# A change to a kernel

A Trainium2 kernel in raw Bass. Each change is traced through the code before it is run; then its result is given, and at the end why.

## The inputs

From the reference program:

~~~python
kernel_name = 'mk_seq_preln_d1_jaxref_r8_549cf1'
_drawn_inputs = setup_inputs
def setup_inputs(seed: int=0):
    np.random.seed(seed)
    _w = jnp.asarray
    def _L0_attn_setup():
        import jax, jax.numpy as jnp
        import numpy as np
        EPS = 1e-05
        HEADS = 16
        DIM_HEAD = 64
        SCALE = DIM_HEAD ** (-0.5)
        def _layernorm(x, g, b):
            mu = jnp.mean(x, axis=-1, keepdims=True)
            var = jnp.var(x, axis=-1, keepdims=True)
            return (x - mu) * jax.lax.rsqrt(var + EPS) * g + b
        key = jax.random.key(seed)
        ks = jax.random.split(key, 4)
        b, n, dim = (2, 256, 128)
        inner = HEADS * DIM_HEAD
        x = jax.random.normal(ks[0], (b, n, dim), dtype=jnp.float32)
        Wq = jax.random.normal(ks[1], (dim, inner), dtype=jnp.float32) * dim ** (-0.5)
        Wkv = jax.random.normal(ks[2], (dim, 2 * DIM_HEAD), dtype=jnp.float32) * dim ** (-0.5)
        Wo = jax.random.normal(ks[3], (inner, dim), dtype=jnp.float32) * inner ** (-0.5)
        return {'x': x, 'ln1_g': jnp.ones((dim,), jnp.float32), 'ln1_b': jnp.zeros((dim,), jnp.float32), 'Wq': Wq, 'Wkv': Wkv, 'Wo': Wo, 'ln2_g': jnp.ones((dim,), jnp.float32), 'ln2_b': jnp.zeros((dim,), jnp.float32)}
    _L0_attn_in = _L0_attn_setup()
    def _L0_ffn_setup():
        import jax, jax.numpy as jnp
        import numpy as np
        H = 128
        F = 512
        E = 8
        TOP_K = 2
        B, S = (1, 256)
        key = jax.random.key(seed)
        k0, k1, k2, k3 = jax.random.split(key, 4)
        hidden_states = jax.random.normal(k0, (B, S, H), dtype=jnp.float32)
        gate_w = jax.random.normal(k1, (E, H), dtype=jnp.float32) * 0.02
        gate_up_w = jax.random.normal(k2, (E, 2 * F, H), dtype=jnp.float32) * 0.02
        down_w = jax.random.normal(k3, (E, H, F), dtype=jnp.float32) * 0.02
        return {'hidden_states': hidden_states, 'gate_w': gate_w, 'gate_up_w': gate_up_w, 'down_w': down_w}
    _L0_ffn_in = _L0_ffn_setup()
    _d = {'L0_attn_x': _L0_attn_in['x'], 'L0_attn_ln1_g': _L0_attn_in['ln1_g'], 'L0_attn_ln1_b': _L0_attn_in['ln1_b'], 'L0_attn_Wq': _L0_attn_in['Wq'], 'L0_attn_Wkv': _L0_attn_in['Wkv'], 'L0_attn_Wo': _L0_attn_in['Wo'], 'L0_attn_ln2_g': _L0_attn_in['ln2_g'], 'L0_attn_ln2_b': _L0_attn_in['ln2_b'], 'L0_ffn_gate_w': _L0_ffn_in['gate_w'], 'L0_ffn_gate_up_w': _L0_ffn_in['gate_up_w'], 'L0_ffn_down_w': _L0_ffn_in['down_w']}
    _x0 = _d['L0_attn_x']
    _d['L0_attn_x'] = jax.random.normal(jax.random.fold_in(jax.random.key(seed), 1), (4, 512, 128), dtype=_x0.dtype)
    del _x0
    return _d
def setup_inputs(seed=0):
    import zlib
    import numpy as np
    out = dict(_drawn_inputs(seed))
    spreads = {'L0_attn_ln1_g': (1.0, 0.2),
     'L0_attn_ln1_b': (0.0, 0.1),
     'L0_attn_ln2_g': (1.0, 0.2),
     'L0_attn_ln2_b': (0.0, 0.1)}
    factors = {'L0_ffn_gate_w': 8.0, 'L0_ffn_gate_up_w': 8.0, 'L0_ffn_down_w': 8.0}
    for name, (base, spread) in spreads.items():
        noise = np.random.default_rng([zlib.crc32(name.encode()), seed]).standard_normal(out[name].shape)
        drawn = base * np.exp(spread * noise) if base else spread * noise
        out[name] = jnp.asarray(drawn.astype(out[name].dtype))
    for name, factor in factors.items():
        out[name] = (out[name] * factor).astype(out[name].dtype)
    return out
~~~

## The kernel

This version passes the check below. Parts that the changes do not touch are left out, as marked.

~~~python
from contextlib import ExitStack
import concourse.bass as bass
from concourse import mybir
F32 = mybir.dt.float32
F32R = mybir.dt.float32r
U32 = mybir.dt.uint32
ALU = mybir.AluOpType
ACT = mybir.ActivationFunctionType
AX_X = mybir.AxisListType.X
P = 128
HEADS = 16
DH = 64
EPS = 1e-5
UH = 8
UP = UH // 2
JT = 4
TOP_K = 2
# ... lines 18 to 22 left out
def attention_schedule(units):
# ... lines 24 to 27 left out
    for n, kind in enumerate(IN_STEPS):
        place(FIRST_V_AT if kind in ("V", "VC") else -1000 + n, 4, kind, 0, 0)
        for b in range(1, units // 2):
            place(2 * slots * (b - 1) + IN_AT[n] + (LATER if b == 1 else 0), 4, kind, b, 0)
    for b in range(units // 2 - 1):
        at, lag = (AFTER_AT, 2) if b < units // 2 - 2 else (LATE_AFTER_AT, 0.25)
        for n, kind in enumerate(AFTER_STEPS):
# ... lines 35 to 37 left out
    for pair in range(units * UP):
        u, p = divmod(pair, UP)
        at = (-30, -11, *FIRST_Q_AT)[pair] if pair < 4 else 8 * pair - 19 - lead
# ... lines 41 to 52 left out
    for u in range(units):
        after = slots * (u + 1)
# ... lines 55 to 62 left out
        else:
            for c, at in enumerate(LAST_SUM_AT):
                place(after + at, 6, "SUM", u, c)
# ... lines 66 to 71 left out
AFTER_AT = (29, 30, 33, 45, 51, 52, 54, 54, 55, 57, 58, 60, 61, 63, 65, 67, 69, 84, 88, 92, 95)
LATE_AFTER_AT = (29, 30, 33, 40, 45, 47, 48, 48, 49, 50, 52, 53, 54, 54.5, 55, 55, 56, 58, 59, 60, 61)
# ... lines 74 to 82 left out
FIRST_Q_AT = (-3, 3)
# ... lines 84 to 88 left out
BUSY = {"start": 20, "K": 8, "MAX": 5, "V": 3, "rows": 1}
# ... lines 90 to 92 left out
SLOT = P
ROW = P + 2
NOWHERE = 1 << 20
LIST_TILES = (9, 8)
FIRST_TILES = sum(LIST_TILES)
# ... lines 98 to 101 left out
AFTER_STEPS = ("YT", "YSTAT", "YADD", "XSTAT", "XNORM", "X3T", "LOGIT", "CHOOSE0", "CHOOSE1", "CHOOSE2",
               "CHOOSE3", "CHOOSE4", "CHOOSE5", "CHOOSE6", "CHOOSE7", "RANK", "PLACE", "LIST0", "LIST1", "LIST2", "LIST3")
def kernel_body(nc, x, ln1_g, ln1_b, wq, wkv, wo, ln2_g, ln2_b, gate_wT, gate_upT, downT,
                              eye, head_rows, sum_rows, low_parts, lower, out):
    NB, S, D = x.shape
    T = NB * S
    TPB = S // P
    E = gate_wT.shape[1]
    F = gate_upT.shape[2] // 2
    FC = F // P
    UNITS = NB * HEADS // UH
    PAIRS = HEADS // 2
    SCALE = float(DH) ** -0.5
    assert D == P and S == 4 * P and JT == TPB and UNITS == 2 * NB
    x_t = x.rearrange("b (p t) d -> b p t d", t=TPB)
    out_t = out.rearrange("b (p t) d -> b p t d", t=TPB)
    sorted_rows = nc.dram_tensor("sorted_rows", [(E + 1) * T, ROW], F32).ap()
    parts = nc.dram_tensor("parts", [TOP_K * T, P], F32).ap()
    NT = (TOP_K * T + E * (SLOT - 1)) // SLOT
    REST = NT - FIRST_TILES
    JS = T // SLOT
# ... lines 123 to 128 stand in the diff
    first_heads = [head for head, _ in shift_heads]
    last_unit = UNITS - 1
    with ExitStack() as whole:
        def sb(stack, name, shape, dt=F32):
            return stack.enter_context(nc.sbuf_tensor(name, shape, dt))
        def ps(stack, name, shape):
# ... lines 135 to 145 left out
        x1 = sb(whole, "x1", [P, NB * TPB, P])
        yT = sb(whole, "yT", [P, S])
# ... lines 148 to 150 left out
        xr = sb(whole, "xr", [P, TOP_K, TPB, ROW])
        ids = sb(whole, "ids", [P, NB, TOP_K, TPB], U32)
        before = sb(whole, "before", [P, P])
        ones = sb(whole, "ones", [P, P])
        bases = sb(whole, "bases", [P, E])
        steps_of = sb(whole, "steps_of", [P, E, JS])
        places = sb(whole, "places", [P, REST])
# ... lines 158 to 160 left out
        tri = sb(whole, "tri", [P, E, E])
# ... lines 162 to 164 left out
        cmp = sb(whole, "cmp", [P, TPB, E, E])
# ... lines 166 to 168 left out
        pick = sb(whole, "pick", [P, TOP_K, TPB, E])
        upto = sb(whole, "upto", [P, TPB + 1, E])
        rank = sb(whole, "rank", [P, TPB, E])
        of_pick = sb(whole, "of_pick", [P, TOP_K, TPB, E])
        share = sb(whole, "share", [P, TOP_K, TPB])
        place_f = sb(whole, "place_f", [P, TOP_K, TPB])
        place_i = sb(whole, "place_i", [P, TOP_K, TPB], U32)
        more = sb(whole, "more", [P, E])
        more_upto = sb(whole, "more_upto", [P, E])
# ... lines 178 to 188 stand in the diff
        sumsel = sb(whole, "sumsel", [P, 3, 32])
        headsel = sb(whole, "headsel", [P, UP, P], F32R)
        sums = sb(whole, "sums", [P, S])
        spread = sb(whole, "spread", [P, SPREAD])
        rinv = sb(whole, "rinv", [P, SPREAD])
        halves = sb(whole, "halves", [P, 2, SPREAD], F32R)
        rhl = sb(whole, "rhl", [P, S], F32R)
        raw = sb(whole, "raw", [P, RAW_SLOTS, S])
        ao = sb(whole, "ao", [P, 2, S])
        wof = sb(whole, "wof", [P, PAIRS, P])
        q_ps = ps(whole, "q_ps", [P, S])
        pv_ps = ps(whole, "pv_ps", [P, S])
        sum_ps = ps(whole, "sum_ps", [P, S])
        y_ps = ps(whole, "y_ps", [P, S])
        assert (NB - 1) % 2 == 1 and E == EXPERTS and S % SLOT == 0
        half_set = sem("half_set")
        idle_set = sem("idle_set")
        x1_in = [sem(f"x1_in{b}") for b in range(NB)]
# ... lines 207 to 233 left out
        tiles_ready = sem("tiles_ready")
        w_in = [sem(f"w_in{e}") for e in range(E)]
        down_mm = sem("down_mm")
        xs_in = [sem(f"xs_in{k}") for k in range(FIRST_TILES)] + [sem(f"xs_pair{n}") for n in range((REST + 1) // 2)]
        def tile_in(k):
            return k if k < FIRST_TILES else FIRST_TILES + (k - FIRST_TILES) // 2
        def tiles_with(k):
            return sum(tile_in(n) == tile_in(k) for n in range(NT))
        count = {"dve": 0, "pool": 0, "ln": 0, "ln_pool": 0, "ln_dve": 0}
        def link(dve, ins):
            ins.then_inc(dve_own, 1)
            count["dve"] += 1
            dve.wait_ge(dve_own, count["dve"])
        def link_pool(pool, ins):
            ins.then_inc(pool_own, 1)
            count["pool"] += 1
            pool.wait_ge(pool_own, count["pool"])
        norm_of = {"STAT0": xn_ready, "YSTAT": y_normed, "XSTAT": x3_ready}
        applied = [(norm_of[kind], b + 2 if kind == "STAT0" else b + 1) for kind, b, _ in
                   [*steps, *((kind, LB, 0) for kind in AFTER_STEPS)] if kind in norm_of]
        def ln_moments(dve, tile):
            if count["ln_dve"]:
                dve.wait_ge(ln_rstd, count["ln_dve"])
# ... lines 257 to 263 left out
        def ln_rsqrt(pool, twice=False):
            scale, add = (1.0 + EPS, EPS * EPS) if twice else (1.0, EPS)
            count["ln_pool"] += 1
            pool.wait_ge(ln_stats, count["ln_pool"])
            if count["ln_pool"] >= 2:
                pool.wait_ge(*applied[count["ln_pool"] - 2])
# ... lines 270 to 272 left out
            nc.gpsimd.tensor_tensor(offset[:, :], neg_mean[:, :], rstd[:, :], ALU.mult).then_inc(ln_rstd, 1)
        def ln_apply(act, dst, src, tiles=range(TPB)):
            count["ln"] += 1
            act.wait_ge(ln_rstd, count["ln"])
# ... lines 277 to 314 left out
        def after_scalar(act, kind, b, bank):
# ... lines 316 to 323 left out
            if kind == "XNORM":
                if b >= 1:
                    act.wait_ge(x3_turned, b)
                    act.wait_ge(x3_copied, b)
                    act.wait_ge(rows_sent, 16 * TOP_K * TPB * b)
                ln_apply(act, xr[:, 0, :, 0:P], x1[:, b * TPB:(b + 1) * TPB, :]).then_inc(x3_ready, 1)
            if kind == "X3T":
                act.wait_ge(x3_turned, b + 1)
                nc.scalar.activation(x3T[:, :], bank[:, :], ACT.Copy).then_inc(x3T_ready, 1)
# ... lines 333 to 337 left out
        def add_offset(pool, b):
            tiles = x1[:, b * TPB:(b + 1) * TPB, :]
            pool.wait_ge(xn_ready, b + 2)
            pool.wait_ge(consts2_in, 64)
            nc.gpsimd.tensor_tensor(tiles, tiles, b2[:, :].unsqueeze(1).broadcast_to([P, TPB, P]),
                                    ALU.add).then_inc(x1_offset, 1)
        def after_gpsimd(pool, kind, b):
            if kind in ("YSTAT", "XSTAT"):
                if b == LB:
                    count["ln_pool"] += 1
                    pool.wait_ge(ln_stats, count["ln_pool"])
# ... lines 349 to 351 left out
            if kind == "YADD" and b < LB:
                pool.wait_ge(y_normed, b + 1)
                pool.wait_ge(x1_offset, b + 1)
                tiles = x1[:, b * TPB:(b + 1) * TPB, :]
                link_pool(pool, nc.gpsimd.tensor_tensor(z[:, :, :], z[:, :, :],
                                                        g2[:, :].unsqueeze(1).broadcast_to([P, TPB, P]), ALU.mult))
                nc.gpsimd.tensor_tensor(tiles, tiles, z[:, :, :], ALU.add).then_inc(y_added, 1)
            if kind == "PLACE":
                if b == 0:
                    pool.wait_ge(rows_filled, 16 * FILLS)
                else:
                    pool.wait_ge(rows_sent, 16 * TOP_K * TPB * b)
# ... lines 364 to 372 left out
        def last_norms(dve, kind, tiles, bank):
            def moments_of(tile):
# ... lines 375 to 380 left out
                nc.vector.tensor_scalar(var_eps[:, :], moments[:, :, 1], EPS, None, ALU.add).then_inc(ln_stats, 1)
                count["ln_dve"] += 1
                link(dve, nc.vector.tensor_scalar(neg_mean[:, :], moments[:, :, 0], -1.0, None, ALU.mult))
            if kind == "YSTAT":
                dve.wait_ge(x3_ready, LB)
                dve.wait_ge(y_added, LB)
                dve.wait_ge(y_turned, NB)
# ... lines 388 to 393 left out
            if kind == "YADD":
                dve.wait_ge(z_ready, NB)
                dve.wait_ge(ln_rstd, count["ln_dve"])
                dve.wait_ge(x1_offset, NB)
# ... lines 398 to 403 left out
            if kind == "XNORM":
                dve.wait_ge(x3_turned, LB)
                dve.wait_ge(x3_copied, LB)
                dve.wait_ge(rows_sent, 16 * TOP_K * TPB * LB)
                dve.wait_ge(ln_rstd, count["ln_dve"])
# ... lines 409 to 412 left out
        def after_vector(dve, kind, b, bank):
            tiles = x1[:, b * TPB:(b + 1) * TPB, :]
            if b == LB:
                last_norms(dve, kind, tiles, bank)
# ... lines 417 to 419 left out
            elif kind == "XSTAT":
                dve.wait_ge(y_added, b + 1)
                ln_moments(dve, tiles)
            if kind == "CHOOSE0":
                logits = bank[:, 0:TPB * E].rearrange("p (t e) -> p t e", e=E)
                dve.wait_ge(logit_mm, b + 1)
                link(dve, nc.vector.tensor_reduce(most[:, :], logits, AX_X, ALU.max))
                nc.vector.tensor_tensor(pr[:, :, :], logits, most[:, :].unsqueeze(2).broadcast_to([P, TPB, E]),
                                        ALU.subtract).then_inc(logit_less, 1)
            if kind == "CHOOSE1":
                dve.wait_ge(prob_exp, b + 1)
                link(dve, nc.vector.tensor_reduce(most[:, :], pr[:, :, :], AX_X, ALU.add))
                link(dve, nc.vector.reciprocal(over[:, :], most[:, :]))
                link(dve, nc.vector.tensor_tensor(pr[:, :, :], pr[:, :, :],
                                                  over[:, :].unsqueeze(2).broadcast_to([P, TPB, E]), ALU.mult))
            if kind == "CHOOSE2":
                other = pr[:, :, :].unsqueeze(2).broadcast_to([P, TPB, E, E])
                this = pr[:, :, :].unsqueeze(3).broadcast_to([P, TPB, E, E])
                nc.vector.tensor_tensor(cmp[:, :, :, :], other, this, ALU.is_gt)
                link(dve, nc.vector.tensor_tensor(eqs[:, :, :, :], other, this, ALU.is_equal))
                link(dve, nc.vector.tensor_tensor(eqs[:, :, :, :], eqs[:, :, :, :],
                                                  tri[:, :, :].unsqueeze(1).broadcast_to([P, TPB, E, E]), ALU.mult))
            if kind == "CHOOSE3":
                link(dve, nc.vector.tensor_tensor(cmp[:, :, :, :], cmp[:, :, :, :], eqs[:, :, :, :], ALU.add))
                link(dve, nc.vector.tensor_reduce(cnt[:, :, :], cmp[:, :, :, :], AX_X, ALU.add))
            if kind == "CHOOSE4":
                if b >= 1:
                    dve.wait_ge(rank_mm, b)
                nc.vector.tensor_scalar(picked[:, :, :], cnt[:, :, :], TOP_K - 0.5, None, ALU.is_lt)
                for n in range(TOP_K):
                    last = nc.vector.tensor_scalar(pick[:, n, :, :], cnt[:, :, :], float(n), None, ALU.is_equal)
# ... lines 451 to 455 left out
                for t in range(TPB):
                    last = nc.vector.tensor_tensor(upto[:, t + 1, :], upto[:, t, :], picked[:, t, :], ALU.add)
# ... lines 458 to 460 left out
            if kind == "CHOOSE5":
                link(dve, nc.vector.tensor_tensor(of_pick[:, :, :, :], pick[:, :, :, :],
                                                  pr[:, :, :].unsqueeze(1).broadcast_to([P, TOP_K, TPB, E]), ALU.mult))
            if kind == "CHOOSE6":
                link(dve, nc.vector.tensor_reduce(share[:, :, :], of_pick[:, :, :, :], AX_X, ALU.add))
                link(dve, nc.vector.tensor_tensor(most[:, :], share[:, 0, :], share[:, 1, :], ALU.add))
            if kind == "CHOOSE7":
                link(dve, nc.vector.reciprocal(over[:, :], most[:, :]))
                nc.vector.tensor_tensor(xr[:, :, :, P], share[:, :, :],
                                        over[:, :].unsqueeze(1).broadcast_to([P, TOP_K, TPB]), ALU.mult)
            if kind == "PLACE":
                dve.wait_ge(rank_mm, b + 1)
                if b == 0:
                    dve.wait_ge(consts_set, 1)
                counted = nc.vector.tensor_tensor(rank[:, :, :], bank[:, 0:TPB * E].rearrange("p (t e) -> p t e", e=E),
                                                  bases[:, :].unsqueeze(1).broadcast_to([P, TPB, E]), ALU.add)
                if b >= LB - 2:
                    link(dve, counted)
                    counted = nc.vector.scalar_tensor_tensor(
# ... lines 480 to 485 stand in the diff
                                                  rank[:, :, :].unsqueeze(1).broadcast_to([P, TOP_K, TPB, E]),
# ... lines 487 to 498 stand in the diff
                if n:
                    link(dve, nc.vector.tensor_tensor(more[:, :], more[:, :], begun[:, 0:E], ALU.subtract))
# ... lines 501 to 537 stand in the diff
        def load_gate_up(sp, e):
            sp.dma_start(raw_w[:, e * 2 * F:(e + 1) * 2 * F], gate_upT[e]).then_inc(w_in[e], 16)
        def load_rows(sp, k, dst):
            at = sp.value_load(tile_at[0:1, 1, k:k + 1], min_val=0, max_val=(E + 1) * T - SLOT)
            sp.dma_start(dst, sorted_rows[bass.ds(at, SLOT), :]).then_inc(xs_in[tile_in(k)], 16)
        names = """wkv_in wq_in wo_in ones_set wkv_split wq_split headsel_set
# ... lines 544 to 557 left out
        def sums_done(eng, heads):
            eng.wait_ge(head_sum, sum(h < heads for h in gpsimd_heads))
            if any(h < heads for h in vector_heads):
                eng.wait_ge(vec_sum, sum(h < heads for h in vector_heads))
        def tail_vector(dve, kind, u, a):
            if kind == "RECIP":
# ... lines 564 to 568 left out
                nc.vector.tensor_tensor(halves[:, 1, :], rinv[:, :], halves[:, 0, :].bitcast(F32),
                                        ALU.subtract).then_inc(recip_done, 1)
            if kind == "NORM":
# ... lines 572 to 576 left out
                nc.vector.tensor_tensor(ao[:, k % 2, :], sum_ps[:, :], raw[:, k % RAW_SLOTS, :],
                                        ALU.mult).then_inc(ao_ready, 1)
        def tail_sync(sp, kind, u):
            if kind == "SPREAD":
# ... lines 581 to 583 left out
                for half in range(2):
                    sp.dma_start(spread[half * P // 2:(half + 1) * P // 2, :],
                                 sums[half:P:32, :]).then_inc(spread_in, 16)
# ... lines 587 to 595 left out
        def tail_scalar(act, kind, u, a):
            if kind == "SUMS":
# ... lines 598 to 600 left out
                nc.scalar.activation(sums[:, :], sum_ps[:, :], ACT.Copy).then_inc(sums_copied, 1)
# ... lines 602 to 607 left out
            if kind == "OUT" and (u * UP + a) % PAIRS == PAIRS - 1:
# ... lines 609 to 614 left out
                nc.scalar.activation(yT[:, :], y_ps[:, :], ACT.Copy).then_inc(y_ready, 1)
# ... lines 616 to 649 left out
        with ExitStack() as att:
# ... lines 651 to 681 left out
            def rows_came(eng, n):
                eng.wait_ge(mrow_in[n % 2], 16 * sum(heads // 2 for _, heads in shift_heads[n % 2:n + 1:2]))
# ... lines 684 to 687 left out
            def _(sp):
                sp.dma_start(x1[:, 0:TPB, :], x_t[0]).then_inc(x1_in[0], 16)
# ... lines 690 to 698 left out
                for half in range(2):
                    for part in range(2):
                        row = part * LOW_ROW + half * UH // 2
                        sp.dma_start(hs_raw[row:row + UH // 2, :, :],
                                     head_rows[half + 2 * part:P:32, :, :]).then_inc(hs_in, 16)
                for b in range(1, NB):
                    sp.dma_start(x1[:, b * TPB:(b + 1) * TPB, :], x_t[b]).then_inc(x1_in[b], 16)
# ... lines 706 to 708 left out
                for kind, u, a in steps:
                    tail_sync(sp, kind, u)
                    if kind == "SHIFT":
# ... lines 712 to 715 left out
                        for h in range(0, heads, 2):
                            slot = (head + h) % Q_SLOTS
                            first = (head % 4 + h) * JT
                            sp.dma_start(q_hm[DH:DH + 1, slot:slot + 2, :].bitcast(F32),
                                         mrow[first:first + 2 * JT, u % 2, :].bitcast(F32)).then_inc(mrow_in[u % 2], 16)
# ... lines 721 to 729 left out
                sp.wait_ge(tiles_ready, 1)
                sp.wait_ge(rows_sent, 16 * TOP_K * TPB * (LB - 1))
# ... lines 732 to 734 left out
            def _(pool):
# ... lines 736 to 738 left out
                def split(raw_ap, high, low, done):
                    link_pool(pool, nc.gpsimd.tensor_scalar(high, raw_ap, 1.0, 1.0, ALU.mult, ALU.mult))
                    nc.gpsimd.tensor_tensor(low, raw_ap, high.bitcast(F32), ALU.subtract).then_inc(done, 1)
# ... lines 742 to 756 left out
                for kind, u, a in steps:
# ... lines 758 to 767 left out
                    if kind == "Q":
# ... lines 769 to 771 left out
                        nc.gpsimd.tensor_scalar(q_hm[0:DH, slots, :], q_hl[0:DH, slots, :].bitcast(F32),
                                                1.0, 1.0, ALU.mult, ALU.mult).then_inc(q_top, 1)
                        if k == 0:
# ... lines 775 to 777 left out
                            for part in range(2):
                                held = slice(part * LOW_ROW, part * LOW_ROW + UH)
                                nc.gpsimd.tensor_scalar(headsel[held, :, :], hs_raw[held, :, :], 1.0, 1.0, ALU.mult,
                                                        ALU.mult).then_inc(headsel_set, 1)
                                pool.wait_ge(headsel_set, part + 1)
                            set_constants(pool)
                    if kind == "EXP" and a % JT == JT - 1:
                        head = u * UH + a // JT
                        if not vector_sums(head):
# ... lines 787 to 790 left out
                            nc.gpsimd.tensor_tensor(fold[:, :, :], prob[:, head % 4, 0:2, :],
                                                    prob[:, head % 4, 2:4, :], ALU.add).then_inc(prob_folded, 1)
# ... lines 793 to 795 left out
                            nc.gpsimd.tensor_tensor(psums[:, head % SUM_SLOTS, :], fold[:, 0, :], fold[:, 1, :],
                                                    ALU.add).then_inc(head_sum, 1)
                    if kind == "XL" and u >= 1:
                        pool.wait_ge(xh_ready, u + 1)
                        nc.gpsimd.tensor_tensor(xl[:, u % 2, :], xnT[:, :], xh[:, u % 2, :].bitcast(F32),
                                                ALU.subtract).then_inc(xl_ready, 1)
# ... lines 802 to 808 left out
            def _(dve):
                nc.vector.memset(kly[DH:DH + 1, :, :].bitcast(F32), 1.0).then_inc(ones_set, 1)
                link(dve, nc.vector.memset(less_max[:, :, :].bitcast(F32), 0.0))
                for kind, u, a in steps:
# ... lines 813 to 822 left out
                    if kind == "XT":
# ... lines 824 to 829 left out
                        nc.vector.tensor_scalar(xnT[:, :], q_ps[:, :], gcol[:, :], bcol[:, :], ALU.mult,
                                                ALU.add).then_inc(xnT_sb, 1)
                    if kind == "XL" and b == 0:
                        dve.wait_ge(xh_ready, 1)
                        nc.vector.tensor_tensor(xl[:, 0, :], xnT[:, :], xh[:, 0, :].bitcast(F32),
                                                ALU.subtract).then_inc(xl_ready, 1)
                    if kind == "KL":
                        dve.wait_ge(kh_ready, b + 1)
                        nc.vector.tensor_tensor(kly[0:DH, b % 2, :], k_bank(b)[0:DH, :],
                                                khh[0:DH, b % 2, :].bitcast(F32),
                                                ALU.subtract).then_inc(kl_ready, 1)
                    if kind == "QLO":
                        for hd in range(2):
                            h = 2 * (u * UP + a) + hd
                            dve.wait_ge(q_hi, h + 1)
                            nc.vector.tensor_tensor(q_hl[DH:P, h % Q_SLOTS, :], q_ps[DH * hd:DH * hd + DH, :],
                                                    q_hl[0:DH, h % Q_SLOTS, :].bitcast(F32),
                                                    ALU.subtract).then_inc(q_lo, 1)
# ... lines 848 to 934 left out
            def _(pe):
# ... lines 936 to 951 left out
                for kind, u, a in steps:
# ... lines 953 to 985 left out
                    if kind == "MAX":
# ... lines 987 to 990 left out
                        if 2 <= k < 12:
                            keep_busy(BUSY["rows"])
# ... lines 993 to 996 left out
                    if kind == "EXP":
# ... lines 998 to 1010 left out
                        keys = slice(jt * P, (jt + 1) * P)
# ... lines 1012 to 1032 left out
                    if (kind, u, a) == ("SUM", last_unit, 1):
                        pe.wait_ge(tiles_ready, 1)
# ... lines 1035 to 1039 left out
        with ExitStack() as moe:
# ... lines 1041 to 1044 left out
            EOW = 16
            xs_first = sb(moe, "xs_first", [P, FIRST_TILES - EARLY_ROWS, ROW])
# ... lines 1047 to 1051 left out
            ht = sb(moe, "ht", [P, 2, F])
            spare = sb(moe, "spare", [P, 1])
            xs_rest = psums[:, :, :].rearrange("p k c -> p (k c)")[:, 0:REST * ROW].rearrange("p (k c) -> p k c", c=ROW)
            eow = raw[:, :, :].rearrange("p k c -> p (k c)")[:, 0:EOW * P].rearrange("p (k c) -> p k c", c=P)
            part_in = raw_w[:, 0:NB * TOP_K * S].rearrange("p (b n t d) -> p b n t d", b=NB, n=TOP_K, t=TPB)
            gate_ps = ps(moe, "gate_ps", [P, 2, F])
# ... lines 1058 to 1064 stand in the diff
                    return xs_early[:, k, :]
                return xs_first[:, k - EARLY_ROWS, :] if k < FIRST_TILES else xs_rest[:, k - FIRST_TILES, :]
            names = """wh_ready wd_in xt_mm xeh_ready xel_ready gate_mm up_mm gelu_done ha_ready ht_mm ht_ready
                eow_ready out_ready out_sent wl_ready wl_pool""".split()
            (wh_ready, wd_in, xt_mm, xeh_ready, xel_ready, gate_mm, up_mm, gelu_done, ha_ready, ht_mm, ht_ready,
             eow_ready, out_ready, out_sent, wl_ready, wl_pool) = [sem(n) for n in names]
            parts_sent = [sem(f"parts_sent{n}") for n in range(EOW)]
            parts_in = [sem(f"parts_in{b}") for b in range(NB)]
            BETWEEN = {"YT": 3, "YSTAT": 3, "YADD": 4, "XSTAT": 4, "XNORM": 5, "X3T": 6, "LOGIT": 6, "CHOOSE0": 6, "CHOOSE1": 7,
                       "CHOOSE2": 7, "CHOOSE3": 8, "CHOOSE4": 8, "RANK": 9, "CHOOSE5": 9,
                       "CHOOSE6": 9, "CHOOSE7": 9, "PLACE": 9, "LIST0": 10, "LIST1": 11,
                       "LIST2": 11, "LIST3": 12}
            SEND_AT = 9
            ROW_SENDS = range(SEND_AT, SEND_AT + TOP_K * TPB * 2 // 3 + 1)
            assert SEND_AT >= BETWEEN["PLACE"] and EOW >= TOP_K * TPB + 4
# ... lines 1080 to 1082 left out
            def results_due(k):
                due = 0
                for turn in range(3, k + 1):
# ... lines 1086 to 1090 left out
                    due = min(due + step, turn - 2, NT)
                return due
            VECTOR_LOW = 3
            def low_gate_up(eng, e, done):
                eng.wait_ge(wh_ready, e + 1)
                cols = slice(e * GU, (e + 1) * GU)
                eng.tensor_tensor(wl[:, cols], raw_w[:, cols], wh[:, cols].bitcast(F32), ALU.subtract).then_inc(done, 1)
            def low_gate_up_pieces(pool, e):
                pool.wait_ge(wh_ready, e + 1)
                for n in range(2):
                    cols = slice(e * GU + n * F, e * GU + (n + 1) * F)
                    nc.gpsimd.tensor_tensor(wl[:, cols], raw_w[:, cols], wh[:, cols].bitcast(F32),
                                            ALU.subtract).then_inc(wl_pool, 1)
# ... lines 1104 to 1109 stand in the diff
                def load_down(e):
                    sp.dma_start(wd[:, e * DN:(e + 1) * DN].rearrange("p (c n) -> p c n", n=P),
                                 downT[e].rearrange("(c p) n -> p c n", p=P)).then_inc(wd_in, 16)
                tail_sync(sp, "SPREAD", last_unit)
                for k in range(EARLY_ROWS, LIST_TILES[0]):
                    if k == EARLY_ROWS + 1:
                        tail_sync(sp, "GATHER", last_unit)
                    if k - EARLY_ROWS < E // 2:
                        load_down(2 * (k - EARLY_ROWS))
                        load_down(2 * (k - EARLY_ROWS) + 1)
                    load_rows(sp, k, rows(k))
                for n, batches in ((1, NB - 1), (2, NB)):
                    first = sum(LIST_TILES[:n])
                    sp.wait_ge(tiles_ready, n + 1)
# ... lines 1124 to 1139 stand in the diff
                    pool.wait_ge(eow_ready, k + 1)
                    nc.gpsimd.indirect_dma_start(
                        out=parts, out_offset=bass.IndirectOffsetOnAxis(ap=rows(k)[:, P + 1:P + 2].bitcast(U32), axis=0),
                        in_=eow[:, k % EOW, :], in_offset=None, bounds_check=TOP_K * T - 1,
                        oob_is_err=False).then_inc(parts_sent[k % EOW], 16)
                for i in range(EARLY_SENDS, TOP_K * TPB):
# ... lines 1146 to 1149 left out
                for k in range(OPEN, NT + 3):
                    pool.wait_ge(eow_ready, k - 2)
                    for kind in between(k):
                        after_gpsimd(pool, kind, LB)
                    if k in ROW_SENDS:
                        for i in range((3 * (k - SEND_AT) + 1) // 2, min((3 * (k - SEND_AT) + 4) // 2, TOP_K * TPB)):
# ... lines 1156 to 1159 left out
            def _(dve):
                def x_low(k):
# ... lines 1162 to 1164 left out
                    nc.vector.tensor_tensor(xel[:, k % 2, :], xt_ps[:, :], xeh[:, k % 2, :].bitcast(F32),
                                            ALU.subtract).then_inc(xel_ready, 1)
                def hidden(k):
                    dve.wait_ge(gelu_done, k + 1)
                    dve.wait_ge(up_mm, k + 1)
                    if k >= 2:
                        dve.wait_ge(ht_mm, k - 1)
                    nc.vector.tensor_tensor(ha[:, k % 2, :], up_ps[:, k % 2, :], gl[:, k % 2, :],
                                            ALU.mult).then_inc(ha_ready, 1)
                def weigh(k):
# ... lines 1175 to 1182 stand in the diff
                low_gate_up(dve, 1, wl_ready)
                tail_vector(dve, "NORM", last_unit, 0)
                low_gate_up(dve, 2, wl_ready)
                tail_vector(dve, "NORM", last_unit, 1)
                hidden(1)
                tail_vector(dve, "NORM", last_unit, 2)
                tail_vector(dve, "NORM", last_unit, 3)
                hidden(2)
                for k in range(OPEN, NT + 3):
                    weigh(k - 3)
                    if RAW_TILES <= k + 1 < NT:
                        x_low(k + 1)
                    if k < NT:
# ... lines 1196 to 1206 stand in the diff
                    gate_up = slice(e * GU, (e + 1) * GU)
                    act.wait_ge(w_in[e], 16)
                    nc.scalar.activation(wh[:, gate_up], raw_w[:, gate_up], ACT.Copy).then_inc(wh_ready, 1)
                def x_high(k):
                    act.wait_ge(xt_mm, k + 1)
                    if k >= 2:
# ... lines 1213 to 1220 left out
                def take_turned(k):
# ... lines 1222 to 1224 left out
                    nc.scalar.activation(ht[:, k % 2, :], ht_ps[:, :], ACT.Copy).then_inc(ht_ready, 1)
# ... lines 1226 to 1245 left out
                for k in range(OPEN, NT + 3):
                    if k + 1 < NT:
                        x_high(k + 1)
                    if k < NT:
                        gelu(k)
                    if 0 <= k - 1 < NT:
# ... lines 1252 to 1257 stand in the diff
                    if k == 0:
                        pe.wait_ge(raw_ready, UNITS * UP)
                    elif k <= RAW_TILES:
                        pe.wait_ge(xeh_ready, k)
                    else:
                        pe.wait_ge(xel_ready, k - RAW_TILES)
                    pe.wait_ge(xs_in[tile_in(k)], 16 * tiles_with(k))
                    nc.tensor.transpose(xt_ps[:, :], rows(k)[:, 0:P], ident[:, :]).then_inc(xt_mm, 1)
                def weights(k, of_each, first, width):
                    return bass.ds(tile_expert[k] * of_each + first, width)
                def times(dst, k, first):
                    cols = weights(k, GU, first, F)
# ... lines 1270 to 1274 left out
                def turn_hidden(k):
                    pe.wait_ge(ha_ready, k + 1)
                    if k >= 1:
                        pe.wait_ge(ht_ready, k)
                    for c in range(FC):
                        part = slice(c * P, (c + 1) * P)
                        last = nc.tensor.transpose(ht_ps[:, part], ha[:, k % 2, part], ident[:, :])
                    last.then_inc(ht_mm, 1)
# ... lines 1283 to 1293 stand in the diff
                    if kind in ("X3T", "LOGIT", "RANK"):
                        pe.wait_ge(*after_bank_read({"X3T": "YT", "LOGIT": "X3T", "RANK": "LOGIT"}[kind], LB))
                    after_tensor(pe, kind, LB, bank)
                def gate(k):
                    if k < RAW_TILES:
                        pe.wait_ge(xeh_ready, k + 1)
# ... lines 1300 to 1338 left out
                for k in range(OPEN, NT + 2):
                    if k + 1 < NT:
                        turn_in(k + 1)
                    if k < NT:
                        if k in (LIST_TILES[0], FIRST_TILES):
                            pe.wait_ge(tiles_ready, 2 if k < FIRST_TILES else 3)
# ... lines 1345 to 1353 left out
                    if 0 <= k - 1 < NT:
# ... lines 1355 to 1370 left out
    for rest in (0, 2):
# ... lines 1372 to 1401 left out
~~~

## The check

Each version is built for the chip and then run in the instruction-level simulator with its race detector on. The run must end, and the outputs must be finite and agree with the reference within bounds. A version can fail by a data race, a semaphore race, a deadlock, NaN or inf, wrong values, a read of memory that it has not written, or a refusal by the build. The simulator fills memory that was never written with NaN and refuses most reads of bytes that still belong to an earlier tile. The race detector takes semaphore waits and drains, with what follows from them, as order. Queue order serves between TensorE's matmuls and transposes, except in the row-tile case below; on another engine it does not order a compute instruction's write after an earlier compute instruction's read, whatever the distance. It also counts as data races, when nothing orders them, two engines on one PSUM bank and 32-partition quadrant, reads included; two matmuls from different row tiles of one tiling mode into one bank and quadrant; and two Pool instructions in which different Q7 cores both read or both write the same 16 partitions, the cores being counted from each operand's start partition. A wait on an engine's compute instruction covers its earlier compute instructions. Most reads of SBUF or PSUM bytes last written under another tensor's name are refused, padding included.

## Change 1, to the kernel above

~~~diff
--- before.py
+++ after.py
@@ -123,6 +123,7 @@
     for count, batches in ((LIST_TILES[0], NB - 2), (FIRST_TILES, NB - 1)):
         assert count * SLOT < TOP_K * batches * S - E * (SLOT - 1) + SLOT
     LB = NB - 1
+    OLD_TILES = TOP_K * LB * S // SLOT + E - 1
     FILLS = (E + 1) * T // S
     steps = attention_schedule(UNITS)
     shift_heads = shifts(UNITS)
@@ -178,11 +179,17 @@
         begun = sb(whole, "begun", [P, E + 1])
         turned_from = sb(whole, "turned_from", [P, E])
         taken = sb(whole, "taken", [P, E])
-        passed = sb(whole, "passed", [P, REST, E])
+        passed = sb(whole, "passed", [P, REST, 2 * E])
         tile_e = sb(whole, "tile_e", [P, REST])
         tile_j = sb(whole, "tile_j", [P, REST])
         tile_at = sb(whole, "tile_at", [P, 2, NT], U32)
         steps_more = sb(whole, "steps_more", [P, E, JS])
+        steps_old = sb(whole, "steps_old", [P, E, JS])
+        lengths = sb(whole, "lengths", [P, 2 * E])
+        ends = sb(whole, "ends", [P, 2 * E])
+        starts = sb(whole, "starts", [P, 2 * E + 1])
+        jumps = sb(whole, "jumps", [P, 2 * E])
+        second = sb(whole, "second", [P, REST])
         raw_w = sb(whole, "raw_w", [P, E * 2 * F])
         xs_early = sb(whole, "xs_early", [P, EARLY_ROWS, ROW])
         psums = sb(whole, "psums", [P, SUM_SLOTS, S])
@@ -480,6 +487,12 @@
                         out=steps_more[:, :, :], in0=steps_of[:, :, :], scalar=float(SLOT - 1 if b < LB else 0),
                         in1=bank[:, TPB * E:(TPB + 1) * E].unsqueeze(2).broadcast_to([P, E, JS]), op0=ALU.add,
                         op1=ALU.is_lt)
+                if b == LB - 1:
+                    link(dve, counted)
+                    counted = nc.vector.scalar_tensor_tensor(
+                        out=steps_old[:, :, :], in0=steps_of[:, :, :], scalar=0.0,
+                        in1=bank[:, TPB * E:(TPB + 1) * E].unsqueeze(2).broadcast_to([P, E, JS]), op0=ALU.add,
+                        op1=ALU.is_lt)
                 counted.then_inc(rank_read, 1)
                 dve.wait_ge(rank_read, b + 1)
                 link(dve, nc.vector.tensor_tensor(of_pick[:, :, :, :], pick[:, :, :, :],
@@ -487,12 +500,13 @@
                                                   ALU.mult))
                 link(dve, nc.vector.tensor_reduce(place_f[:, :, :], of_pick[:, :, :, :], AX_X, ALU.add))
                 nc.vector.tensor_copy(place_i[:, :, :], place_f[:, :, :]).then_inc(place_ready, 1)
-            if kind in ("LIST0", "LIST1", "LIST2", "LIST3") and b >= LB - 2:
+            if kind in ("LIST0", "LIST1", "LIST2", "LIST3") and LB - 2 <= b < LB:
                 list_tiles(dve, kind, b - (LB - 2))
+            if kind in ("LIST0", "LIST1", "LIST2", "LIST3") and b == LB:
+                list_rest(dve, kind)
         def list_tiles(dve, kind, n):
             first = sum(LIST_TILES[:n])
-            rest = n == len(LIST_TILES)
-            count = REST if rest else LIST_TILES[n]
+            count = LIST_TILES[n]
             links = [P, count, E]
             if kind == "LIST0":
                 link(dve, nc.vector.tensor_reduce(more[:, :], steps_more[:, :, :], AX_X, ALU.add))
@@ -501,37 +515,70 @@
                 other = more[:, :].unsqueeze(1).broadcast_to([P, E, E])
                 link(dve, nc.vector.tensor_tensor(cmp[:, 0, :, :], other, tri[:, :, :], ALU.mult))
                 link(dve, nc.vector.tensor_reduce(more_upto[:, :], cmp[:, 0, :, :], AX_X, ALU.add))
-                if not rest:
-                    link(dve, nc.vector.tensor_scalar(taken[:, :], more_upto[:, :], -1.0, float(count), ALU.mult, ALU.add))
-                    link(dve, nc.vector.scalar_tensor_tensor(out=taken[:, :], in0=taken[:, :], scalar=0.0,
-                                                             in1=more[:, :], op0=ALU.max, op1=ALU.min))
+                link(dve, nc.vector.tensor_scalar(taken[:, :], more_upto[:, :], -1.0, float(count), ALU.mult, ALU.add))
+                link(dve, nc.vector.scalar_tensor_tensor(out=taken[:, :], in0=taken[:, :], scalar=0.0,
+                                                         in1=more[:, :], op0=ALU.max, op1=ALU.min))
                 link(dve, nc.vector.tensor_tensor(more_upto[:, :], more_upto[:, :], more[:, :], ALU.add))
             if kind == "LIST1":
-                link(dve, nc.vector.tensor_tensor(passed[:, 0:count, :], more_upto[:, :].unsqueeze(1).broadcast_to(links),
+                link(dve, nc.vector.tensor_tensor(passed[:, 0:count, 0:E], more_upto[:, :].unsqueeze(1).broadcast_to(links),
                                                   places[:, 0:count].unsqueeze(2).broadcast_to(links), ALU.is_le))
-                link(dve, nc.vector.tensor_reduce(tile_e[:, 0:count], passed[:, 0:count, :], AX_X, ALU.add))
+                link(dve, nc.vector.tensor_reduce(tile_e[:, 0:count], passed[:, 0:count, 0:E], AX_X, ALU.add))
                 if n:
                     link(dve, nc.vector.tensor_tensor(turned_from[:, :], begun[:, 1:E + 1], begun[:, 0:E], ALU.subtract))
                     link(dve, nc.vector.tensor_tensor(more[:, :], more[:, :], turned_from[:, :], ALU.subtract))
             if kind == "LIST2":
-                link(dve, nc.vector.tensor_tensor(passed[:, 0:count, :], passed[:, 0:count, :],
+                link(dve, nc.vector.tensor_tensor(passed[:, 0:count, 0:E], passed[:, 0:count, 0:E],
                                                   more[:, :].unsqueeze(1).broadcast_to(links), ALU.mult))
-                link(dve, nc.vector.tensor_reduce(tile_j[:, 0:count], passed[:, 0:count, :], AX_X, ALU.add))
+                link(dve, nc.vector.tensor_reduce(tile_j[:, 0:count], passed[:, 0:count, 0:E], AX_X, ALU.add))
                 link(dve, nc.vector.tensor_tensor(tile_j[:, 0:count], places[:, 0:count], tile_j[:, 0:count], ALU.subtract))
                 if n:
                     link(dve, nc.vector.tensor_tensor(tile_j[:, 0:count], tile_j[:, 0:count],
                                                       begun[:, 0:1].broadcast_to([P, count]), ALU.add))
-                if not rest:
-                    link(dve, nc.vector.tensor_tensor(begun[:, 0:E], begun[:, 0:E], taken[:, :], ALU.add))
+                link(dve, nc.vector.tensor_tensor(begun[:, 0:E], begun[:, 0:E], taken[:, :], ALU.add))
             if kind == "LIST3":
-                link(dve, nc.vector.tensor_scalar(tile_j[:, 0:count], tile_j[:, 0:count], float(JS - 1), float(SLOT), ALU.min,
-                                                  ALU.mult))
-                link(dve, nc.vector.scalar_tensor_tensor(out=tile_j[:, 0:count], in0=tile_e[:, 0:count], scalar=float(T),
-                                                         in1=tile_j[:, 0:count], op0=ALU.mult, op1=ALU.add))
-                link(dve, nc.vector.tensor_scalar(tile_e[:, 0:count], tile_e[:, 0:count], float(E - 1), None, ALU.min))
-                at = slice(first, first + count)
-                nc.vector.tensor_copy(tile_at[:, 0, at], tile_e[:, 0:count])
-                nc.vector.tensor_copy(tile_at[:, 1, at], tile_j[:, 0:count]).then_inc(tiles_ready, 1)
+                set_list(dve, first, count)
+        def set_list(dve, first, count):
+            link(dve, nc.vector.tensor_scalar(tile_j[:, 0:count], tile_j[:, 0:count], float(JS - 1), float(SLOT), ALU.min,
+                                              ALU.mult))
+            link(dve, nc.vector.scalar_tensor_tensor(out=tile_j[:, 0:count], in0=tile_e[:, 0:count], scalar=float(T),
+                                                     in1=tile_j[:, 0:count], op0=ALU.mult, op1=ALU.add))
+            link(dve, nc.vector.tensor_scalar(tile_e[:, 0:count], tile_e[:, 0:count], float(E - 1), None, ALU.min))
+            at = slice(first, first + count)
+            nc.vector.tensor_copy(tile_at[:, 0, at], tile_e[:, 0:count])
+            nc.vector.tensor_copy(tile_at[:, 1, at], tile_j[:, 0:count]).then_inc(tiles_ready, 1)
+        def list_rest(dve, kind):
+            links = [P, REST, 2 * E]
+            if kind == "LIST0":
+                link(dve, nc.vector.tensor_reduce(more[:, :], steps_more[:, :, :], AX_X, ALU.add))
+                link(dve, nc.vector.tensor_reduce(starts[:, E:2 * E], steps_old[:, :, :], AX_X, ALU.add))
+                link(dve, nc.vector.tensor_copy(starts[:, 0:E], begun[:, 0:E]))
+                link(dve, nc.vector.memset(starts[:, 2 * E:2 * E + 1], 0.0))
+                link(dve, nc.vector.tensor_tensor(lengths[:, 0:E], starts[:, E:2 * E], starts[:, 0:E], ALU.subtract))
+                link(dve, nc.vector.tensor_tensor(lengths[:, E:2 * E], more[:, :], starts[:, E:2 * E], ALU.subtract))
+                for n in range(2):
+                    other = lengths[:, n * E:(n + 1) * E].unsqueeze(1).broadcast_to([P, E, E])
+                    link(dve, nc.vector.tensor_tensor(cmp[:, n, :, :], other, tri[:, :, :], ALU.mult))
+                    link(dve, nc.vector.tensor_reduce(ends[:, n * E:(n + 1) * E], cmp[:, n, :, :], AX_X, ALU.add))
+                link(dve, nc.vector.tensor_tensor(ends[:, :], ends[:, :], lengths[:, :], ALU.add))
+                link(dve, nc.vector.tensor_tensor(ends[:, E:2 * E], ends[:, E:2 * E],
+                                                  ends[:, E - 1:E].broadcast_to([P, E]), ALU.add))
+            if kind == "LIST1":
+                link(dve, nc.vector.tensor_tensor(passed[:, :, :], ends[:, :].unsqueeze(1).broadcast_to(links),
+                                                  places[:, :].unsqueeze(2).broadcast_to(links), ALU.is_le))
+                link(dve, nc.vector.tensor_reduce(tile_e[:, :], passed[:, :, :], AX_X, ALU.add))
+                link(dve, nc.vector.tensor_tensor(jumps[:, :], starts[:, 1:2 * E + 1], starts[:, 0:2 * E], ALU.subtract))
+                link(dve, nc.vector.tensor_tensor(jumps[:, :], lengths[:, :], jumps[:, :], ALU.subtract))
+                link(dve, nc.vector.tensor_scalar(second[:, :], tile_e[:, :], float(E) - 0.5, float(-E), ALU.is_gt, ALU.mult))
+                link(dve, nc.vector.tensor_tensor(tile_e[:, :], tile_e[:, :], second[:, :], ALU.add))
+            if kind == "LIST2":
+                link(dve, nc.vector.tensor_tensor(passed[:, :, :], passed[:, :, :],
+                                                  jumps[:, :].unsqueeze(1).broadcast_to(links), ALU.mult))
+                link(dve, nc.vector.tensor_reduce(tile_j[:, :], passed[:, :, :], AX_X, ALU.add))
+                link(dve, nc.vector.tensor_tensor(tile_j[:, :], places[:, :], tile_j[:, :], ALU.subtract))
+                link(dve, nc.vector.tensor_tensor(tile_j[:, :], tile_j[:, :], starts[:, 0:1].broadcast_to([P, REST]),
+                                                  ALU.add))
+            if kind == "LIST3":
+                set_list(dve, FIRST_TILES, REST)
         tile_expert = []
         def load_expert(pe, k):
             tile_expert.append(pe.value_load(tile_at[0:1, 0, k:k + 1], min_val=0, max_val=E - 1))
@@ -1058,7 +1105,9 @@
             up_ps = ps(moe, "up_ps", [P, 2, F])
             ht_ps = q_ps
             xt_ps = pv_ps[:, 0:P]
-            down_ps = sum_ps[:, 0:P]
+            TWO_BANKS = 14
+            def down_ps(k):
+                return (y_ps if k >= TWO_BANKS and k % 2 else sum_ps)[:, 0:P]
             bank = y_ps
             def rows(k):
                 if k < EARLY_ROWS:
@@ -1104,6 +1153,13 @@
                     pool.wait_ge(wl_pool, 2 * (e - VECTOR_LOW) + n + 1)
             def sent(eng, k):
                 eng.wait_ge(parts_sent[k % EOW], 16 * (k // EOW + 1))
+            def load_part(eng, b, n):
+                eng.dma_start(part_in[:, b, n, :, :], parts[n * T + b * S:n * T + (b + 1) * S, :].rearrange(
+                    "(p t) d -> p t d", t=TPB)).then_inc(parts_in[b], 16)
+            def store_half(eng, half):
+                eng.wait_ge(out_ready, LB + half + 1)
+                t = slice(half * TPB // 2, (half + 1) * TPB // 2)
+                eng.dma_start(out_t[LB][:, t, :], x1[:, LB * TPB:NB * TPB, :][:, t, :]).then_inc(out_sent, 16)
             block2 = moe.enter_context(nc.Block())
             @block2.sync
             def _(sp):
@@ -1124,16 +1180,19 @@
                     sp.wait_ge(rows_sent, 16 * TOP_K * TPB * batches)
                     for k in range(first, first + LIST_TILES[n] if n == 1 else NT):
                         load_rows(sp, k, rows(k))
+                for k in range(OLD_TILES - EOW, OLD_TILES):
+                    sent(sp, k)
+                for b in range(LB):
+                    for n in range(TOP_K):
+                        load_part(sp, b, n)
+                for b in range(LB):
+                    sp.wait_ge(out_ready, b + 1)
+                    sp.dma_start(out_t[b], x1[:, b * TPB:(b + 1) * TPB, :]).then_inc(out_sent, 16)
                 for k in range(NT - EOW, NT):
                     sent(sp, k)
-                for b in range(NB):
-                    for n in range(TOP_K):
-                        sp.dma_start(part_in[:, b, n, :, :], parts[n * T + b * S:n * T + (b + 1) * S, :].rearrange(
-                            "(p t) d -> p t d", t=TPB)).then_inc(parts_in[b], 16)
-                for b in range(NB):
-                    sp.wait_ge(out_ready, b + 1)
-                    sp.dma_start(out_t[b], x1[:, b * TPB:(b + 1) * TPB, :]).then_inc(out_sent, 16)
-                sp.wait_ge(out_sent, 16 * NB)
+                load_part(sp, LB, 0)
+                store_half(sp, 0)
+                sp.wait_ge(out_sent, 16 * (LB + 2))
             @block2.gpsimd
             def _(pool):
                 def send(k):
@@ -1175,8 +1234,13 @@
                     dve.wait_ge(down_mm, k + 1)
                     if k >= EOW:
                         sent(dve, k - EOW)
-                    nc.vector.tensor_scalar(eow[:, k % EOW, :], down_ps[:, :], rows(k)[:, P:P + 1], None,
+                    nc.vector.tensor_scalar(eow[:, k % EOW, :], down_ps(k), rows(k)[:, P:P + 1], None,
                                             ALU.mult).then_inc(eow_ready, 1)
+                def add_parts(b, t):
+                    tiles = x1[:, b * TPB:(b + 1) * TPB, :][:, t, :]
+                    dve.wait_ge(parts_in[b], 32)
+                    link(dve, nc.vector.tensor_tensor(tiles, tiles, part_in[:, b, 0, t, :], ALU.add))
+                    nc.vector.tensor_tensor(tiles, tiles, part_in[:, b, 1, t, :], ALU.add).then_inc(out_ready, 1)
                 tail_vector(dve, "RECIP", last_unit, 0)
                 low_gate_up(dve, 0, wl_ready)
                 hidden(0)
@@ -1196,11 +1260,10 @@
                         hidden(k)
                     for kind in between(k):
                         after_vector(dve, kind, LB, bank)
-                for b in range(NB):
-                    tiles = x1[:, b * TPB:(b + 1) * TPB, :]
-                    dve.wait_ge(parts_in[b], 32)
-                    link(dve, nc.vector.tensor_tensor(tiles, tiles, part_in[:, b, 0, :, :], ALU.add))
-                    nc.vector.tensor_tensor(tiles, tiles, part_in[:, b, 1, :, :], ALU.add).then_inc(out_ready, 1)
+                    if NT - 2 <= k < NT - 2 + LB:
+                        add_parts(k - (NT - 2), slice(0, TPB))
+                for half in range(2):
+                    add_parts(LB, slice(half * TPB // 2, (half + 1) * TPB // 2))
             @block2.scalar
             def _(act):
                 def high_weights(e):
@@ -1252,6 +1315,10 @@
                         take_turned(k - 1)
                     for kind in between(k):
                         after_scalar(act, kind, LB, bank)
+                for k in range(NT - EOW, NT):
+                    sent(act, k)
+                load_part(act, LB, 1)
+                store_half(act, 1)
             @block2.tensor
             def _(pe):
                 def turn_in(k):
@@ -1283,11 +1350,11 @@
                 def down(k):
                     pe.wait_ge(ht_ready, k + 1)
                     if k >= 1:
-                        pe.wait_ge(eow_ready, k)
+                        pe.wait_ge(eow_ready, k - 1 if k > TWO_BANKS else k)
                     else:
                         pe.wait_ge(ao_ready, UNITS * UP)
                     for c in range(FC):
-                        last = nc.tensor.matmul(down_ps[:, :], ht[:, k % 2, c * P:(c + 1) * P],
+                        last = nc.tensor.matmul(down_ps(k), ht[:, k % 2, c * P:(c + 1) * P],
                                                 wd[:, weights(k, DN, c * P, P)], start=c == 0, stop=c == FC - 1)
                     last.then_inc(down_mm, 1)
                 def between_step(kind):
~~~

### Trace

**Step 1. Hunks in order.**
- `OLD_TILES` is a new constant.
- `passed` widens to 2E columns. New SBUF tensors: `steps_old`, `lengths`, `ends`, `starts`, `jumps`, `second`.
- PLACE at b == LB-1 gains a third read of `bank`, into `steps_old`.
- The last list moves from `list_tiles` to `list_rest`; `set_list` is factored out.
- `down_ps` becomes a function over `sum_ps` and `y_ps`.
- `load_part` and `store_half` are added.
- Sync loads and stores batches 0..2 early, then handles half of the last batch.
- DVE gets `add_parts`, partly inside the loop. ACT gets a tail of waits, one load and one store.
- PE `down` relaxes its wait on `eow_ready`.

**Step 2. Constants.** NB=4, S=512, T=2048, E=8, TPB=4, LB=3, JS=16, EOW=16. NT=(4096+1016)//128=39, FIRST_TILES=17, REST=22. OLD_TILES=2*3*512//128+7=31.

**Step 3. Is 31 a true bound on tiles holding rows of batches 0..2?** `steps_old` uses scalar 0.0, the form used at b == LB for the complete counts, so its sum over j is the ceiling of count/128. Eight ceilings over 3072 rows total at most (3072+1016)//128=31. The first 17 tiles come from whole-tile counts (scalar SLOT-1), so `begun` never exceeds `steps_old` and `lengths[:, 0:E]` is not negative. The old segments then fill at most 14 places after tile 16, so every old row lies in tiles 0..30. The bound holds, exactly.

**Step 4. Arithmetic of `list_rest`.** For place p in segment m, the wanted index is starts[m]+p-ends[m-1]. The sum of `jumps` below m is ends[m-1]-(starts[m]-starts[0]). Subtracting it from p and adding `starts[:, 0:1]` gives the wanted value. For m=E..2E-1, `second` is -8 since tile_e > 7.5, which restores the expert. Past every segment tile_e is 16, reduced to 8, and starts[2E]=0 gives p-total. The row is then 8*T plus at most 15*128, the extra region of `sorted_rows`, within the `load_rows` limit. `tile_e` is clamped to 7 after the row is formed. The values agree.

**Step 5. Are new names written before they are read?** `starts` gets columns E..2E-1, 0..7 and 16 before `lengths` and `jumps` read it. `ends` is filled by two reduces, then used in place. The addition into columns 8..15 reads column 7, which it does not write. `cmp[:, n]` with n=0,1 fits TPB=4. `steps_old` is written at b=2 and read at b=3; `dve.wait_ge(rank_read, b + 1)` follows it. Every producer in `list_rest` passes through `link`, so same-engine reads have a semaphore, which the Trainium skill's VectorE page requires.

**Step 6. The PLACE insertion.** The prior `counted` is linked once, and the replacement carries `rank_read`. No instruction gets two increments. The new instruction has one PSUM input (`bank`) and one SBUF input, legal for VectorE. The `bank` release comes after all three reads.

**Step 7. Does `down` collide in `y_ps`?** k<14 uses `sum_ps`; 14 is even, also `sum_ps`; 15 is `y_ps`, 16 `sum_ps`, 17 `y_ps`.
- down(14) waits for 14: weigh(13) has read `sum_ps`.
- down(15) waits for 14; its bank is the other one.
- down(16) waits for 15: weigh(14) has read `sum_ps`.
- down(17) waits for 16: weigh(15) has read `y_ps`.
- down(38) waits for 37: weigh(36) has read `sum_ps`.

The two tensors are separate 2 KiB banks, so weigh(k-1) and down(k) never share one. Could down(15) meet the last use of `bank`? That is PLACE at DVE turn 9. eow_ready 14 comes from weigh(13) at turn 16, and a wait covers DVE's earlier instructions. ACT's earlier reads of `bank` are guarded by PE's `after_bank_read` waits. Closed.

**Step 8. `part_in` lies over `raw_w`, and its loads now start earlier. Who still reads `raw_w`?** It takes columns 0..4095, experts 0..3. DVE's `low_gate_up` 0..2 precedes the weigh loop, and `eow_ready` reaches Pool before `send`. Pool waits on `wh_ready` and on its own `wl_pool` for expert 3. Sync's `sent(sp, 15..30)` therefore follows those reads and ACT's copies. No race with those reads.

**Step 9. Sync's waits by number.** k=15 asks slot 15 for 16; k=16..30 ask slots 0..14 for 32. send(31) may also raise slot 15, but weigh(31) first waited for `sent(dve, 15)`, so increments within a slot are ordered. Final waits: k=23..31 want 32 and k=32..38 want 48, the totals of each slot.

**Step 10. Does the early read of `parts` race with sends of tiles 31..38?** By step 3 those tiles carry batch 3 rows and out-of-bounds ids only, so their addresses are disjoint from rows n*T+b*S for b<3. Were the detector to count the whole of `parts` for an indirect write, this would be a race. The printed kernel has the same structure on `sorted_rows`: list 0 is loaded under `16 * TOP_K * TPB * (LB - 1)` while later scatters to that tensor are outstanding. That is evidence, not proof, for exact addresses.

**Step 11. Can DVE block for ever inside its loop?** At k=37 it has done weigh(0..34), so eow_ready=35, then `add_parts(0)` waits for `parts_in[0]` ≥ 32. Sync needs send(30) from Pool. Pool's turn 37 waits for 35 and can run. If `results_due(37)` is at least 31, send(30) has been issued. The step values in `results_due` are left out. A permanent lag of more than four tiles would deadlock: Pool turn 38 needs weigh(35), which lies behind `add_parts(0)`. The cap `min(due + step, turn - 2, NT)` only matters if some step exceeds 1, so the schedule does catch up after turns 9..14. From a lag of about six, two per turn closes it near turn 20, and due(37) would be 35. The printed lines show no cycle; this point remains partly open.

**Step 12. The tail.** `out_ready` reaches 1..3 at k=37..39, then 4 and 5 from the halves, matching `LB + half + 1`. Sync's stores 0..2 wait for 1..3, and Pool keeps sending meanwhile. `parts_in[3]` gets 16 from Sync and 16 from ACT; the wait is for the full 32. `out_sent` gets 3+2 stores, and the wait is 16*5. The half slices of `x1` are disjoint, so storing half 0 beside adding half 1 is safe. ACT's DMAs touch only DRAM and SBUF.

**Step 13. Space.** Growth is 704+512+64+64+68+64+88 = 1564 bytes per partition before padding. The total cannot be formed, since many sizes are left out.

**Step 14. Weighing.** No certain fault was met. The riskiest new access is the read of `parts` for batches 0..2 while later tiles scatter, closed by `sent(sp, k)` up to tile 30 with the 31-tile bound. After it come the unseen send schedule (D) and the unseen space total (H). The forecast is a pass.

Verdict before the run: it passes the check (chance of passing: 80 in 100).

### Result

The version passed the check. It also gave the right result on a Trainium2 chip.

## Why change 1 passed

A near version failed with a data race:

~~~text
PsumBankConflict: PSUM bank conflict (core 0): PE WRITE(sum_ps) and the earlier DVE READ(sum_ps) both use PSUM bank 2, partitions 0-31, and nothing orders them: the earlier instruction is DVE instruction #793 and engine PE is only synchronized with DVE instructions through #792.
[cut]
~~~

From that version to this one:

~~~diff
--- before.py
+++ after.py
@@ -1351,5 +1351,5 @@
                     pe.wait_ge(ht_ready, k + 1)
                     if k >= 1:
-                        pe.wait_ge(eow_ready, k - 1 if k >= TWO_BANKS else k)
+                        pe.wait_ge(eow_ready, k - 1 if k > TWO_BANKS else k)
                     else:
                         pe.wait_ge(ao_ready, UNITS * UP)
~~~

The easiest place to break is the first tile after the switch. `down_ps(k)` returns `sum_ps` for every k below `TWO_BANKS` and for even k from 14 on, so 13 and 14 both use it and alternation starts only at 15. `down(14)` must therefore wait for `weigh(13)`, that is `eow_ready` 14. The line `k - 1 if k > TWO_BANKS else k` gives 14 at k = 14. At k = 15 the bank is `y_ps`, which no `weigh` has read yet; from k = 16 the wait of k - 1 covers `weigh(k - 2)`, the last reader of the same bank.

The near version had `k >= TWO_BANKS`. At k = 14 it waited for 13, which covers `weigh(12)` only, while `weigh(13)` could still read `sum_ps`. The message fits: PE writes `sum_ps` against an earlier DVE read, with PE synchronised one DVE instruction short (#792, not #793). The message gives no tile index, but the one line that differs only adds, at k = 14, the wait for `weigh(13)`, so #793 is `weigh(13)`. No other k changes between the two versions.

The deciding rule is in the message and the PSUM page: two engines on one bank and 32-partition quadrant need an order.

The trace in hindsight. Step 7 decided it: its bullet "down(14) waits for 14: weigh(13) has read `sum_ps`" names exactly the order that the near version lacked. Step 7's summary is false: "weigh(k-1) and down(k) never share one". For k = 1 to 14 both use `sum_ps`, and only the wait for k orders them; from 15 on they differ.

Step 14 ranked the `parts` read riskiest, although the near fault was in step 7's place. The pass settles three doubts: the indirect sends beside the read of `parts` (step 10), the deadlock over `results_due` (step 11) and space (step 13). Step 11 rested on left-out step values and a guessed lag, step 10 partly on another buffer's pattern.

To carry over. When one PSUM buffer becomes two from a given index and the wait is relaxed, work out bank and wait value at the switch index itself. There the tile before may still use the same bank, and if it does, the relaxed wait must start one tile later.
